# A change to a kernel

A Trainium2 kernel in raw Bass. Each change is traced through the code before it is run; then its result is given, and at the end why.

## The inputs

From the reference program:

~~~python
kernel_name = 'mk_decoder_postln_d1_seqx_r8_5469e0'
~~~

The reference program's inputs, by name, type and shape:

~~~text
x: float32 [16, 64, 512]
ctx_4096: float32 [16, 64, 512]
L0_attn_Wq: float32 [512, 512]
L0_attn_Wk: float32 [512, 128]
L0_attn_Wv: float32 [512, 128]
L0_attn_Wo: float32 [512, 512]
L0_xattn_Wq: float32 [512, 64]
L0_xattn_Wkv: float32 [1024, 64]
L0_xattn_Wout: float32 [64, 512]
L0_xattn_b_out: float32 [64]
L0_xattn_g: float32 [1, 64, 1]
L0_ffn_gate_w: float32 [16, 512]
L0_ffn_bias: float32 [16]
L0_ffn_Wg: float32 [16, 256, 512]
L0_ffn_Wu: float32 [16, 256, 512]
L0_ffn_Wd: float32 [16, 512, 256]
L0_ffn_Sg: float32 [256, 512]
L0_ffn_Su: float32 [256, 512]
L0_ffn_Sd: float32 [512, 256]
~~~

## The kernel

This version passes the check below. Parts that the changes do not touch are left out, as marked.

~~~python
from contextlib import ExitStack
import concourse.bass as bass
import concourse.mybir as mybir
import numpy as np
F32, F16, BF16, U32 = mybir.dt.float32, mybir.dt.float16, mybir.dt.bfloat16, mybir.dt.uint32
ALU = mybir.AluOpType
ACT = mybir.ActivationFunctionType
AX = mybir.AxisListType
B, S, H = 16, 64, 512
PAIRS = B // 2
HC = H // 128
NHQ, NHKV, D = 32, 8, 16
REP = NHQ // NHKV
NKV = NHKV * D
XH, XD = 8, 64
E, TOPK, I = 16, 4, 256
# ... lines 17 to 28 left out
def due(count):
    return not isinstance(count, int) or count > 0
def decoder_layer(nc, d):
    ctx = ExitStack()
    with ctx:
        def sb(name, shape, dt=F32):
            return ctx.enter_context(nc.sbuf_tensor(name, shape, dt))
        pairs_stack = ExitStack()
        def sb_pairs(name, shape, dt=F32):
            return pairs_stack.enter_context(nc.sbuf_tensor(name, shape, dt))
        def sem(name):
            return ctx.enter_context(nc.semaphore(name))
# ... lines 41 to 48 left out
        before = sb("before", [128, E, E])
# ... lines 50 to 61 left out
        xwq_h = sb_pairs("xwq_h", [128, H], F16)
        xwq_l = sb_pairs("xwq_l", [128, H], F16)
        xwk_h = sb_pairs("xwk_h", [128, H], F16)
        xwk_l = sb_pairs("xwk_l", [128, H], F16)
        wv_in = sb_pairs("wv_in", [XD, XH, XD])
        wout_in = sb_pairs("wout_in", [XD, XH, XD])
        pbd = sb_pairs("pbd", [128, XH, 2, XD])
        pmean = sb_pairs("pmean", [128, XH])
        xvec = sb_pairs("xvec", [128, 2 + XD])
# ... lines 71 to 98 left out
        xs = sb_pairs("xs", [128, 2, H], F16)
# ... lines 100 to 105 left out
        m_t = sb_pairs("m_t", [128, 4, 2, XD])
        qmx = sb_pairs("qmx", [128, 8, XH])
        qsum = sb_pairs("qsum", [128, 8, XH])
        qrec = sb_pairs("qrec", [128, 8, XH])
        q_e = sb_pairs("q_e", [128, 2, H])
# ... lines 111 to 131 left out
        pk = ctx.enter_context(nc.psum_tensor("pk", [128, 1024], F32))
        px = ctx.enter_context(nc.psum_tensor("px", [128, 1024], F32))
        pgu = pk[:].rearrange("p (i c) -> p i c", i=2)
        py = px[:].rearrange("p (i c) -> p i c", i=2)
# ... lines 136 to 145 left out
        s_kmm, s_kmax, s_kexp, s_ktr, s_kts = (sem(n) for n in ("s_kmm", "s_kmax", "s_kexp", "s_ktr", "s_kts"))
        s_kx, s_kxs, s_m, s_krec, s_mts = (sem(n) for n in ("s_kx", "s_kxs", "s_m", "s_krec", "s_mts"))
        s_qmm, s_qmax, s_qsub, s_qexp, s_qsum, s_qrec = (sem(n) for n in ("s_qmm", "s_qmax", "s_qsub", "s_qexp", "s_qsum", "s_qrec"))
        s_qnorm, s_qtr, s_xq = (sem(n) for n in ("s_qnorm", "s_qtr", "s_xq"))
# ... lines 150 to 179 left out
        def q_runs(j, u, lag, own, prev):
            return own if u - 2 - lag >= 0 else prev
        def k_tile(j, u):
            return (j + 1, u - 1) if u >= 1 else (j, 7)
        def k_runs(u, attend, own):
            return attend if u >= 1 else own
# ... lines 186 to 190 left out
        with nc.Block() as block:
# ... lines 192 to 247 left out
            def _(pe):
# ... lines 249 to 292 left out
                    if b == 0:
                        pe.wait_ge(s_bias, j + 1)
                    else:
                        pe.wait_ge(s_aexp, 2 * j + 1)
                    for g in range(4):
                        pe.matmul(pa[:, 256 * g:256 * g + 256], pick_g[:, g, :], bias_t[:, 256 * b:256 * b + 256],
                                  start=(g % 2 == 0), stop=False)
                    for i in range(2):
                        for half in range(2):
                            g, rows = 2 * half + i, slice(64 * half, 64 * half + 64)
                            mm = pe.matmul(pa[:, 256 * g:256 * g + 256], kbd[rows, b, 2 * i:2 * i + 2].rearrange("p i m -> p (i m)"),
                                           q_t[rows, b].rearrange("p r q -> p (r q)"), start=False, stop=(i == 1))
                    mm.then_inc(s_sct, 1)
                def weigh_values(j, b):
                    lo = 1024 - 1024 * b
                    pe.wait_ge(s_aexp, 2 * j + b + 1)
                    for gp in range(4):
                        pe.matmul(pa[32 * gp:32 * gp + 32, lo:lo + 256],
                                  vbd[:, b, gp].rearrange("p g d -> p (g d)"), prob_t[:, b, gp, :], start=True, stop=True)
                    for gp in range(4):
                        mm = pe.matmul(pa[32 * gp:32 * gp + 32, lo + 256:lo + 512], ones_gd[:], prob_t[:, b, gp, :],
                                       start=True, stop=True)
                    mm.then_inc(s_pv, 1)
                def out_proj(j):
                    pe.wait_ge(s_ot, j + 1)
                    for r in range(REP):
                        mm = pe.matmul(pa[:, 1024:1536], o_t[:, r].rearrange("p b q -> p (b q)"), wo[:, r, :],
                                       start=(r == 0), stop=(r == REP - 1))
                    mm.then_inc(s_wo, 1)
                def setup():
                    pe.wait_ge(s_wraw, 16 * len(RAW))
                    for h in range(XH):
                        for b in range(2):
                            mm = pe.matmul(pf[64 * b:64 * b + 64, 64 * h:64 * h + 64], wv_in[:, h, :], wout_in[:, h, :],
                                           start=True, stop=True)
                    mm.then_inc(s_setp, 1)
                def start():
                    pe.wait_ge(s_wl, 2)
                    qkv(0)
                    setup()
                    pe.wait_ge(s_const, 16 * len(CONSTS))
                    pe.wait_ge(s_setv, SETM)
                    pe.wait_ge(s_seta, SETA)
                    pe.wait_ge(s_setg, SETG)
                def k_product(j, u):
                    b, dt = u // 4, u % 4
                    if dt == 0:
                        pe.wait_ge(s_cl, 2 * j + b + 1)
                    if due(8 * j + u):
                        pe.wait_ge(s_kexp, 8 * j + u)
                    pe.matmul(pk[:, 0:512], xwk_h[:, 128 * dt:128 * dt + 128], cs[:, b, :], start=True, stop=False)
                    pe.matmul(pk[:, 0:512], xwk_l[:, 128 * dt:128 * dt + 128], cs[:, b, :], start=False,
                              stop=True).then_inc(s_kmm, 1)
                def k_turn(j, u):
                    pe.wait_ge(s_kexp, 8 * j + u + 1)
                    if due(8 * j + u):
                        pe.wait_ge(s_kts, 8 * j + u)
                    for t in range(4):
                        mm = pe.transpose(pk[:, 512 + 128 * t:640 + 128 * t], k_e[:, u % 2, 128 * t:128 * t + 128], ident[:])
                    mm.then_inc(s_ktr, 1)
                def k_contract(j):
                    pe.wait_ge(s_kts, 8 * j + 8)
                    pe.wait_ge(s_ld_ct, 16 * (j + 1))
                    if due(j):
                        pe.wait_ge(s_mts, j)
                    else:
                        pe.wait_ge(s_setv, SETV)
                    if due(j - 1):
                        pe.wait_ge(s_score, j - 1)
                    for t in range(4):
                        for b in range(2):
                            mm = pe.matmul(pf[64 * b:64 * b + 64, :], ctxt_st[:, t, 64 * b:64 * b + 64], k_t[:, b, t, :],
                                           start=(t == 0), stop=(t == 3))
                    mm.then_inc(s_kx, 1)
                def k_matrix(j):
                    pe.wait_ge(s_kxs, j + 1)
                    if due(j):
                        pe.wait_ge(s_vln, j)
                    for h in range(XH):
                        p = 64 * (h % 2)
# ... lines 373 to 386 stand in the diff
                    if due(8 * j + u):
                        pe.wait_ge(s_xq, 8 * j + u)
                    for t in range(4):
                        mm = pe.transpose(px[:, 512 + 128 * t:640 + 128 * t], q_e[:, u % 2, 128 * t:128 * t + 128], ident[:])
                    mm.then_inc(s_qtr, 1)
                def final(j, own):
                    pe.wait_ge(s_mts, j + 1)
                    if own:
                        pe.wait_ge(s_kxs, j + 2)
                    elif due(j):
                        pe.wait_ge(s_score, j)
                    pe.wait_ge(s_xq, 8 * j + 8)
                    for t in range(4):
                        for b in range(2):
                            mm = pe.matmul(pf[64 * b:64 * b + 64, :], m_t[:, t, b, :], x_q[:, b, t, :],
                                           start=(t == 0), stop=(t == 3))
                    mm.then_inc(s_fin, 1)
                def variance(j):
                    pe.wait_ge(s_osq, j + 1)
                    pe.matmul(pf[:], onesbd[:], osq[:], start=True, stop=True).then_inc(s_var, 1)
                def turn_x2(j, own):
                    pe.wait_ge(s_ln2, 4 * j + 4)
                    if own:
                        pe.wait_ge(s_mts, j + 2)
                    pe.wait_ge(s_vln, j + 1)
                    for c in range(HC):
                        mm = pe.transpose(pf[:, 128 * c:128 * c + 128], x2_st[:, 128 * c:128 * c + 128], ident[:])
                    mm.then_inc(s_x2t, 1)
                def gate(j):
                    pe.wait_ge(s_xfl, j + 1)
                    pe.wait_ge(s_xfh, j + 1)
                    parts = [(xf_h, gw_h), (xf_h, gw_l), (xf_l, gw_h), (xf_l, gw_l)]
                    for i, (x, w) in enumerate(parts):
                        for c in range(HC):
                            mm = pe.matmul(pf[:, 0:E], x[:, bass.ds(j, 1), c, :].rearrange("p o t -> p (o t)"), w[:, c, :],
                                           start=(i == 0 and c == 0), stop=(i == 3 and c == HC - 1))
                    mm.then_inc(s_gate, 1)
                def iteration(j, attend, own, prev, older):
                    for u in range(8):
                        qj, qu = q_tile(j, u, 0)
                        tj, tu = q_tile(j, u, 2)
                        au = a_unit(j, u)
                        if q_runs(j, u, 2, own, prev):
                            q_turn(tj, tu)
                        if attend:
                            k_product(j + 1, u)
                        if k_runs(u, attend, own):
                            k_turn(*k_tile(j, u))
                        if attend and au == 6:
# ... lines 436 to 442 stand in the diff
                            k_contract(j)
                        if own and u == 6:
                            k_matrix(j)
                        if prev and u == 7:
                            turn_x2(j - 1, own)
                        if prev and u == 5:
                            variance(j - 1)
                        if prev and u == 4:
                            final(j - 1, own)
                        if attend:
                            if u == 0 and follows(j):
                                qkv(j + 1)
                            if au == 1:
                                turn_qk(j + 1)
                            if au in (2, 3):
                                scores(j + 1, au - 2)
                            if au in (4, 5):
                                scores_t(j + 1, au - 4)
                            if au == 7:
                                out_proj(j + 1)
                        if older and u == 0:
                            gate(j - 2)
                walk(pe, start, iteration)
            @block.scalar
            def _(act):
                def split_x(j):
                    act.wait_ge(s_ld_xt, 16 * (j + 1))
                    if due(j):
                        act.wait_ge(s_qkv, j)
                    act.activation(xt_h[:], xt_st[:], ACT.Copy).then_inc(s_xh, 1)
                def values(j):
                    act.wait_ge(s_rope, 4 * j + 3)
                    if due(j):
                        act.wait_ge(s_pv, j)
                    for b in range(2):
                        for g in range(2):
                            act.activation(vbd[64 * g:64 * g + 64, b, :, g, :],
                                           pa[64 * b:64 * b + 64, 640:768].rearrange("p (a g d) -> p a g d", a=4, g=2)[:, :, g, :],
                                           ACT.Copy, scale=1 / WS).then_inc(s_vbd, 1)
                def q_out(j):
                    act.wait_ge(s_qkt, j + 1)
                    if due(2 * j):
                        act.wait_ge(s_sct, 2 * j)
                    act.activation(q_t[:].rearrange("p b r q -> p r b q"),
                                   pa[:, 1024:1536].rearrange("p (r b q) -> p r b q", r=REP, b=2), ACT.Copy).then_inc(s_qts, 1)
                def shift_out(j):
                    act.wait_ge(s_sht, j + 1)
                    act.activation(bias_t[64:128, :], pa[64:128, 1024:1536], ACT.Copy).then_inc(s_bias, 1)
                def a_exp(j, b):
                    act.wait_ge(s_sct, 2 * j + b + 1)
                    if due(2 * j - 1 + b):
                        act.wait_ge(s_pv, 2 * j - 1 + b)
                    act.activation(prob_t[:, b].rearrange("p g c -> p (g c)"), pa[:, 0:1024],
                                   ACT.Exp, scale=D ** -0.5).then_inc(s_aexp, 1)
                def a_total(j):
                    act.wait_ge(s_pv, 2 * j + 2)
                    if due(j):
                        act.wait_ge(s_ot, j)
                    act.activation(arec[:].rearrange("p (b c) -> p b c", b=2), BACK[:, :, 256:512], ACT.Ln).then_inc(s_aln, 1)
                    act.wait_ge(s_aln, j + 1)
                    act.activation(arec[:], arec[:], ACT.Exp, scale=-1.0).then_inc(s_arec, 1)
                def root1(j):
                    act.wait_ge(s_ln1, 4 * j + 3)
                    act.activation(ln1[:], mv1[:, 1:2], ACT.Ln, bias=eps[:]).then_inc(s_rs1, 1)
                    act.wait_ge(s_rs1, 2 * j + 1)
                    act.activation(rstd1[:], ln1[:], ACT.Exp, scale=-0.5).then_inc(s_rs1, 1)
                def split_c(j, b):
                    act.wait_ge(s_ld_c, 16 * (j + 1))
                    if due(8 * j - 4 + 4 * b):
                        act.wait_ge(s_kmm, 8 * j - 4 + 4 * b)
                    act.activation(cs[64 * b:64 * b + 64, b, :], ctx_st[64 * b:64 * b + 64, :], ACT.Copy).then_inc(s_ch, 1)
                def split_x1(j, b):
                    act.wait_ge(s_ln1, 4 * j + 4)
                    if due(8 * j - 4 + 4 * b):
                        act.wait_ge(s_qmm, 8 * j - 4 + 4 * b)
                    act.activation(xs[64 * b:64 * b + 64, b, :],
                                   xres[64 * b:64 * b + 64, bass.ds(j, 1), :].rearrange("p o h -> p (o h)"),
                                   ACT.Copy).then_inc(s_x1h, 1)
                def k_exp(j, u):
                    b, dt = u // 4, u % 4
# ... lines 523 to 528 left out
                    act.activation(k_e[:, u % 2, :], pk[:, 0:512], ACT.Exp, bias=kmx[:, u:u + 1], scale=-1.0,
                                   accum_out=ksum[:, dt, b:b + 1]).then_inc(s_kexp, 1)
                def k_out(j, u):
# ... lines 532 to 536 left out
                    act.activation(k_t[:, b, :, 128 * dt:128 * dt + 128],
                                   pk[:, 512:1024].rearrange("p (t c) -> p t c", t=4), ACT.Copy).then_inc(s_kts, 1)
# ... lines 539 to 543 left out
                def q_exp(j, u):
                    act.wait_ge(s_qsub, 8 * j + u + 1)
                    act.activation(q_e[:, u % 2, :], q_e[:, u % 2, :], ACT.Exp, scale=1 / WS).then_inc(s_qexp, 1)
                def q_tout(j, u):
                    b, nt = u // 4, u % 4
# ... lines 549 to 552 left out
                    act.activation(x_q[:, b, :, 128 * nt:128 * nt + 128],
                                   px[:, 512:1024].rearrange("p (t c) -> p t c", t=4), ACT.Copy).then_inc(s_xq, 1)
# ... lines 555 to 578 left out
                def setup():
                    act.wait_ge(s_wraw, 16 * len(RAW))
                    act.activation(xwq_h[:], xw_in[:, 0, :], ACT.Copy, scale=WS).then_inc(s_seta, 1)
# ... lines 582 to 588 left out
                def iteration(j, attend, own, prev, older):
                    for u in range(8):
                        qj, qu = q_tile(j, u, 0)
                        tj, tu = q_tile(j, u, 2)
# ... lines 593 to 595 left out
                        if attend and au == 1:
                            values(j + 1)
                        if own and u == 1:
                            split_x1(j, 0)
                        if attend and au == 2:
                            q_out(j + 1)
                        if attend and au == 4:
# ... lines 603 to 605 left out
                        if q_runs(j, u, 2, own, prev):
                            q_tout(tj, tu)
                        if k_runs(u, attend, own):
                            k_out(*k_tile(j, u))
                        if prev:
# ... lines 611 to 614 left out
                        if own and u == 0:
                            root1(j)
                        if attend:
                            k_exp(j + 1, u)
                        if q_runs(j, u, 0, own, prev):
                            q_exp(qj, qu)
                        if attend == 2 and u == x_unit(j):
# ... lines 622 to 624 left out
                        if attend and u == 0:
                            split_c(j + 1, 1)
                        if own:
                            if u == 2:
                                split_x1(j, 1)
                            if u == 1:
                                kx_out(j)
                        if prev and u == 4:
                            if not due(j - 1):
                                act.wait_ge(s_setv, SETV)
                            centre(j - 1)
                        if attend:
                            if au in (4, 5):
                                a_exp(j + 1, au - 4)
                            if au == 6:
                                a_total(j + 1)
                        if attend == 2 and u == 6:
                            split_c(j + 2, 0)
                act.preload_act_table_set("natural_log_exp_and_others")
                act.wait_ge(s_wqkv, 16)
                for c in range(0, HC, 2):
                    act.activation(wqkv_h[:, c:c + 2, :], w_in[:, c:c + 2, :], ACT.Copy, scale=WS).then_inc(s_wh, 1)
                walk(act, start, iteration)
            @block.vector
            def _(dve):
                def rotate(j):
                    dve.wait_ge(s_qkv, j + 1)
                    if due(j):
                        dve.wait_ge(s_qkt, j)
                    qk = pa[:, 0:H + NKV].rearrange("p (a b c) -> p a b c", b=2, c=8)
                    n = NHQ + NHKV
                    dve.tensor_tensor(qk_cos[:].rearrange("p a b c -> p a (b c)"), qk.rearrange("p a b c -> p a (b c)"),
                                      rope[:, 0, :].unsqueeze(1).to_broadcast([128, n, 16]), ALU.mult).then_inc(s_rope, 1)
                    for half in range(2):
                        dve.tensor_tensor(qk_sin[:, :, half, :], qk[:, :, 1 - half, :],
                                          rope[:, 1, 8 * half:8 * half + 8].unsqueeze(1).to_broadcast([128, n, 8]),
                                          ALU.mult).then_inc(s_rope, 1)
                    dve.wait_ge(s_rope, 4 * j + 3)
                    dve.tensor_tensor(qk_cos[:], qk_cos[:], qk_sin[:], ALU.add).then_inc(s_rope, 1)
                def key_blocks(j):
                    dve.wait_ge(s_qkt, j + 1)
                    if due(2 * j):
                        dve.wait_ge(s_sct, 2 * j)
                    dve.tensor_tensor(kbd[:],
                                      pa[:, 768:896].rearrange("p (b m) -> p b m", b=2).unsqueeze(2).to_broadcast([128, 2, 4, S]),
                                      kmask[:].unsqueeze(1).unsqueeze(3).to_broadcast([128, 2, 4, S]), ALU.mult).then_inc(s_kbd, 1)
                def a_max(j, b):
                    dve.wait_ge(s_sc, 2 * j + b + 1)
                    if b == 0:
                        if due(2 * j):
                            dve.wait_ge(s_shift, 2 * j)
                    dve.tensor_reduce(amax[:, b, :], pa[:, 0:1024].rearrange("p (g m) -> p g m", m=S), AX.X, ALU.max).then_inc(s_amax, 1)
                def a_shift(j):
                    hi = shift[:, :, 64:72, :].rearrange("p b c r -> p b (c r)")
                    lo = shift[:, :, 96:104, :].rearrange("p b c r -> p b (c r)")
                    dve.wait_ge(s_amax, 2 * j + 2)
                    if due(j):
                        dve.wait_ge(s_sht, j)
                    dve.tensor_scalar(hi, amax[:], -1.0, None, ALU.mult).then_inc(s_shift, 1)
                    dve.wait_ge(s_shift, 2 * j + 1)
                    dve.scalar_tensor_tensor(lo, amax[:], -1.0, hi, ALU.mult, ALU.subtract).then_inc(s_shift, 1)
                def o_norm(j):
                    dve.wait_ge(s_arec, j + 1)
                    if due(j):
                        dve.wait_ge(s_wo, j)
                    dve.tensor_tensor(o_t[:].rearrange("p r b q -> p b r q"),
                                      BACK[:, :, 0:256].rearrange("p b (r q) -> p b r q", r=REP),
                                      arec[:].rearrange("p (b r q) -> p b r q", r=REP, b=2), ALU.mult).then_inc(s_ot, 1)
                def norm1_stats(j):
                    dve.wait_ge(s_wo, j + 1)
                    dve.wait_ge(s_ld_x, 16 * (j + 1))
                    dve.tensor_tensor(y1[:], pa[:, 1024:1536], x_st[:], ALU.add).then_inc(s_ln1, 1)
                    dve.wait_ge(s_ln1, 4 * j + 1)
                    dve.bn_stats(st1[:], y1[:]).then_inc(s_ln1, 1)
                    dve.wait_ge(s_ln1, 4 * j + 2)
                    dve.memset(pause[:], 0.0)
                    dve.bn_aggr(mv1[:], st1[:]).then_inc(s_ln1, 1)
                def norm1(j):
                    dve.wait_ge(s_rs1, 2 * j + 2)
                    dve.tensor_scalar(xres[:, bass.ds(j, 1), :].rearrange("p o h -> p (o h)"), y1[:], mv1[:, 0:1], rstd1[:],
                                      ALU.subtract, ALU.mult).then_inc(s_ln1, 1)
                def k_max(j, u):
                    dve.wait_ge(s_kmm, 8 * j + u + 1)
# ... lines 708 to 721 stand in the diff
                    dve.tensor_reduce(qsum[:, u, :], q_e[:, u % 2, :].rearrange("p (h d) -> p h d", d=XD), AX.X,
                                      ALU.add).then_inc(s_qsum, 1)
                    dve.wait_ge(s_qsum, 8 * j + u + 1)
                    if due(8 * j - 7 + u):
                        dve.wait_ge(s_qnorm, 8 * j - 7 + u)
                    dve.reciprocal(qrec[:, u, :], qsum[:, u, :]).then_inc(s_qrec, 1)
                def k_sums(j):
                    dve.wait_ge(s_kexp, 8 * j + 8)
                    if due(j):
                        dve.wait_ge(s_mts, j)
                    dve.reciprocal(krec[:], ksum[:]).then_inc(s_krec, 1)
                def m_out(j):
                    dve.wait_ge(s_m, j + 1)
                    dve.wait_ge(s_krec, j + 1)
                    if due(j):
                        dve.wait_ge(s_fin, j)
                    dve.scalar_tensor_tensor(m_t[:].rearrange("p t b o -> p (t b) o"),
                                             pf[:].rearrange("p (g o) -> p g o", o=XD), XD ** -0.5,
                                             krec[:].rearrange("p t b -> p (t b)").unsqueeze(2).to_broadcast([128, 8, XD]),
                                             ALU.mult, ALU.mult).then_inc(s_mts, 1)
                def norm2_stats(j):
                    dve.wait_ge(s_rst, j + 1)
                    dve.scalar_tensor_tensor(y2[:], oc[:], xvec[:, 1:2], ort[:], ALU.mult, ALU.mult).then_inc(s_ln2, 1)
                    dve.wait_ge(s_ln2, 4 * j + 1)
                    dve.tensor_tensor(y2[:], y2[:], xres[:, bass.ds(j, 1), :].rearrange("p o h -> p (o h)"),
                                      ALU.add).then_inc(s_y2, 1)
                    dve.wait_ge(s_y2, j + 1)
                    dve.bn_stats(st2[:], y2[:]).then_inc(s_ln2, 1)
                    dve.wait_ge(s_ln2, 4 * j + 2)
                    dve.memset(pause[:], 0.0)
                    dve.bn_aggr(mv2[:], st2[:]).then_inc(s_ln2, 1)
                def norm2(j):
                    dve.wait_ge(s_rs2, 2 * j + 2)
                    if due(j):
                        dve.wait_ge(s_x2st, j)
                    dve.tensor_scalar(x2_st[:], y2[:], mv2[:, 0:1], rstd2[:], ALU.subtract, ALU.mult).then_inc(s_ln2, 1)
                def x2t_lo(j):
                    dve.wait_ge(s_xfh, j + 1)
                    dve.tensor_tensor(xf_l[:, bass.ds(j, 1)].rearrange("p o c t -> p (o c t)"), pf[:],
                                      xf_h[:, bass.ds(j, 1)].rearrange("p o c t -> p (o c t)"), ALU.subtract).then_inc(s_xfl, 1)
                def setup():
                    dve.wait_ge(s_const, 16 * len(CONSTS))
                    dve.tensor_copy(mask_q[:], mask_q_in).then_inc(s_setv, 1)
                    dve.tensor_copy(mask_k[:], mask_k_in).then_inc(s_setv, 1)
                    dve.wait_ge(s_wraw, 16 * len(RAW))
                    dve.tensor_reduce(bmean[:], xvec[:, 2:2 + XD], AX.X, ALU.add).then_inc(s_setv, 1)
                    dve.wait_ge(s_seta, SETA)
                    for raw, hi, lo in ((xw_in[:, 0, :], xwq_h[:], xwq_l[:]), (gw_in[:], gw_h[:], gw_l[:])):
                        dve.scalar_tensor_tensor(lo, raw, WS, hi, ALU.mult, ALU.subtract).then_inc(s_setv, 1)
                    dve.scalar_tensor_tensor(xwk_l[:], xw_in[:, 1, :], -1.0, xwk_h[:], ALU.mult, ALU.subtract).then_inc(s_setv, 1)
                def setup_values():
                    dve.wait_ge(s_setp, 1)
                    dve.tensor_reduce(pmean[:], pf[:].rearrange("p (h o) -> p h o", o=XD), AX.X, ALU.add).then_inc(s_setv, 1)
                    dve.scalar_tensor_tensor(bc[:], bmean[:], -1 / XD, xvec[:, 0:1], ALU.mult, ALU.add).then_inc(s_setv, 1)
                    dve.wait_ge(s_setv, 12)
                    dve.tensor_scalar(pmean[:], pmean[:], 1 / XD, None, ALU.mult).then_inc(s_setv, 1)
                    dve.wait_ge(s_setv, 14)
                    for b in range(2):
                        rows = slice(64 * b, 64 * b + 64)
                        dve.tensor_tensor(pbd[rows, :, b, :], pf[rows, :].rearrange("p (h o) -> p h o", o=XD),
                                          pmean[rows, :].unsqueeze(2).to_broadcast([64, XH, XD]), ALU.subtract).then_inc(s_setv, 1)
                def start():
                    setup()
                    rotate(0)
                    setup_values()
                    dve.wait_ge(s_setv, SETM)
                def iteration(j, attend, own, prev, older):
                    for u in range(8):
                        qj, qu = q_tile(j, u, 0)
                        tj, tu = q_tile(j, u, 1)
# ... lines 792 to 798 stand in the diff
                        if own and u == 0:
                            k_sums(j)
# ... lines 801 to 807 stand in the diff
                            norm2(j - 1)
                        if own and u == 0:
                            norm1(j)
                        if attend:
                            if u == 0 and follows(j):
                                rotate(j + 1)
                            if au == 1:
                                key_blocks(j + 1)
                            if au in (2, 3):
                                a_max(j + 1, au - 2)
                            if au == 3:
                                a_shift(j + 1)
                            if au == 7:
                                norm1_stats(j + 1)
                        if prev and u == 5:
                            norm2_stats(j - 1)
                dve.memset(vbd[:], 0.0).then_inc(s_setv, 1)
                dve.memset(zero[:], 0.0).then_inc(s_setv, 1)
                dve.memset(pbd[:], 0.0).then_inc(s_setv, 1)
                dve.memset(eps[:], EPS).then_inc(s_setv, 1)
                dve.memset(shift[:], 0.0).then_inc(s_setv, 1)
                for c in range(0, HC, 2):
                    dve.wait_ge(s_wh, c // 2 + 1)
                    dve.scalar_tensor_tensor(wqkv_l[:, c:c + 2, :], w_in[:, c:c + 2, :], WS, wqkv_h[:, c:c + 2, :],
                                             ALU.mult, ALU.subtract).then_inc(s_wl, 1)
                walk(dve, start, iteration)
            @block.gpsimd
            def _(pool):
                def setup():
                    pool.wait_ge(s_const, 16 * len(CONSTS))
                    pool.tensor_copy(identb[:], ident[:]).then_inc(s_setg, 1)
                    pool.tensor_copy(pick_g[:], pick_in).then_inc(s_setg, 1)
                    pool.tensor_copy(bias_t[0:64, :], bias_in[0:64, :]).then_inc(s_setg, 1)
                def q_norm(j, u):
                    pool.wait_ge(s_qrec, 8 * j + u + 1)
                    q = q_e[:, u % 2, :].rearrange("p (h d) -> p h d", d=XD)
                    pool.tensor_tensor(q, q, qrec[:, u, :].unsqueeze(2).to_broadcast([128, XH, XD]),
                                       ALU.mult).then_inc(s_qnorm, 1)
                def keep_x2(j):
                    pool.wait_ge(s_ln2, 4 * j + 4)
                    pool.wait_ge(s_x2t, j + 1)
                    pool.tensor_copy(xres[:, bass.ds(j, 1), :].rearrange("p o h -> p (o h)"), x2_st[:]).then_inc(s_x2st, 1)
                def split_x(j):
                    pool.wait_ge(s_ld_xt, 16 * (j + 1))
                    pool.wait_ge(s_xh, j + 1)
                    if due(j):
                        pool.wait_ge(s_qkv, j)
                    pool.tensor_tensor(xt_l[:], xt_st[:], xt_h[:], ALU.subtract).then_inc(s_xl, 1)
                def split_c(j, b):
                    pool.wait_ge(s_ch, 2 * j + b + 1)
                    if due(8 * j - 4 + 4 * b):
                        pool.wait_ge(s_kmm, 8 * j - 4 + 4 * b)
                    pool.tensor_tensor(cs[64 - 64 * b:128 - 64 * b, b, :], ctx_st[64 * b:64 * b + 64, :],
                                       cs[64 * b:64 * b + 64, b, :], ALU.subtract).then_inc(s_cl, 1)
                def split_x1(j, b):
                    pool.wait_ge(s_x1h, 2 * j + b + 1)
                    if due(8 * j - 4 + 4 * b):
                        pool.wait_ge(s_qmm, 8 * j - 4 + 4 * b)
                    pool.tensor_tensor(xs[64 - 64 * b:128 - 64 * b, b, :],
                                       xres[64 * b:64 * b + 64, bass.ds(j, 1), :].rearrange("p o h -> p (o h)"),
                                       xs[64 * b:64 * b + 64, b, :], ALU.subtract).then_inc(s_x1l, 1)
                def start():
                    split_x(0)
                    setup()
                    pool.wait_ge(s_setg, SETG)
                    split_c(0, 0)
                    pool.wait_ge(s_cl, 1)
                def iteration(j, attend, own, prev, older):
                    for u in range(8):
                        tj, tu = q_tile(j, u, 1)
                        if attend and u == 1:
                            pool.wait_ge(s_cl, 2 * j + 4)
                        if own and u in (2, 3):
                            pool.wait_ge(s_x1l, 2 * j + u - 1)
                        if attend == 2 and u == 7:
                            pool.wait_ge(s_cl, 2 * j + 5)
                        if q_runs(j, u, 1, own, prev):
                            q_norm(tj, tu)
                        if own or attend:
                            if u < 3:
                                if due(8 * j + u - 2):
                                    pool.wait_ge(s_qnorm, 8 * j + u - 2)
                        if attend and u == 0:
# ... lines 891 to 893 left out
                        if own and u in (1, 2):
                            split_x1(j, u - 1)
                        if attend == 2:
# ... lines 897 to 953 left out
        earlier = sb("earlier", [128, E, E])
# ... lines 955 to 984 left out
        GU = [pk[:, 0:512], pk[:, 512:1024], px[:, 0:512], px[:, 512:1024]]
        gate_t = pk[:].rearrange("p (i c) -> p i c", i=2)[:, :, 0:BLOCK]
        up_t = px[:].rearrange("p (i c) -> p i c", i=2)[:, :, 0:BLOCK]
# ... lines 988 to 990 left out
        with nc.Block() as block:
# ... lines 992 to 1260 left out
            def _(dve):
# ... lines 1262 to 1268 left out
                def route(part):
# ... lines 1270 to 1288 left out
                    if part == 1:
                        step(dve.tensor_reduce(total[:], top[:, :, 0:TOPK], AX.X, ALU.add))
# ... lines 1291 to 1299 left out
                        step(dve.tensor_reduce(begin[:], earlier[:], AX.X, ALU.add))
                        step(dve.tensor_tensor(end[:], begin[:], blocks[:], ALU.add))
                        step(dve.tensor_scalar(by_pair[:], count[:, 0:BLOCKS // 2], 2.0, end[:, E - 1:E], ALU.mult, ALU.is_lt))
                        step(dve.tensor_reduce(pairs_f[:], by_pair[:], AX.X, ALU.add))
# ... lines 1304 to 1307 left out
                        step(dve.tensor_reduce(row_f[:], owner[:], AX.X, ALU.add))
# ... lines 1309 to 1311 left out
                    if part == 2:
# ... lines 1313 to 1315 left out
                        step(dve.tensor_reduce(slot[:], pick[:], AX.X, ALU.add))
# ... lines 1317 to 1465 left out
def layouts(i):
# ... lines 1467 to 1474 left out
    b, g = i["L0_xattn_b_out"], i["L0_xattn_g"].reshape(XD)
# ... lines 1476 to 1495 left out
    return {
# ... lines 1497 to 1505 left out
        "wv": c(xwkv[H:].reshape(XH, XD, XD).transpose(1, 0, 2)),
        "wout": c(i["L0_xattn_Wout"].T.reshape(XH, XD, XD).transpose(1, 0, 2)),
        "xvec": c(np.concatenate([dup(b[:, None]), dup(g[:, None]), np.broadcast_to(b, (128, XD))], 1)),
# ... lines 1509 to 1527 left out
~~~

## The check

Each version is built for the chip and then run in the instruction-level simulator with its race detector on. The run must end, and the outputs must be finite and agree with the reference within bounds. A version can fail by a data race, a semaphore race, a deadlock, NaN or inf, wrong values, a read of memory that it has not written, or a refusal by the build. The simulator fills memory that was never written with NaN and refuses most reads of bytes that still belong to an earlier tile.

## Change 1, to the kernel above

~~~diff
--- before.py
+++ after.py
@@ -373,14 +373,19 @@
                         mm = pe.matmul(pf[p:p + 64, 128 * (h // 2):128 * (h // 2) + 128], kx[:, 64 * h:64 * h + 64],
                                        pbd[:, h].rearrange("p b o -> p (b o)"), start=True, stop=True)
                     mm.then_inc(s_m, 1)
-                def q_product(j, u):
+                def q_product(j, u, two):
                     b, nt = u // 4, u % 4
+                    out = (pk if two and u % 2 else px)[:, 0:512]
                     if nt == 0:
                         pe.wait_ge(s_x1l, 2 * j + b + 1)
-                    if due(8 * j + u):
+                    if two and (j, u) != (PAIRS - 2, 6):
+                        pe.wait_ge(s_qsub, 8 * j + u - 1)
+                    elif due(8 * j + u):
                         pe.wait_ge(s_qsub, 8 * j + u)
-                    pe.matmul(px[:, 0:512], xs[:, b, 128 * nt:128 * nt + 128], xwq_h[:], start=True, stop=False)
-                    pe.matmul(px[:, 0:512], xs[:, b, 128 * nt:128 * nt + 128], xwq_l[:], start=False,
+                    if two and (j, u) == (PAIRS - 2, 7):
+                        pe.wait_ge(s_kexp, 8 * PAIRS)
+                    pe.matmul(out, xs[:, b, 128 * nt:128 * nt + 128], xwq_h[:], start=True, stop=False)
+                    pe.matmul(out, xs[:, b, 128 * nt:128 * nt + 128], xwq_l[:], start=False,
                               stop=True).then_inc(s_qmm, 1)
                 def q_turn(j, u):
                     pe.wait_ge(s_qnorm, 8 * j + u + 1)
@@ -436,7 +441,7 @@
                             weigh_values(j + 1, 0)
                             weigh_values(j + 1, 1)
                         if q_runs(j, u, 0, own, prev):
-                            q_product(qj, qu)
+                            q_product(qj, qu, not attend)
                         if attend and au == 4:
                             turn_shift(j + 1)
                         if own and u == 1:
@@ -708,14 +713,16 @@
                     if due(8 * j - 7 + u):
                         dve.wait_ge(s_kexp, 8 * j - 7 + u)
                     dve.tensor_reduce(kmx[:, u:u + 1], pk[:, 0:512], AX.X, ALU.min).then_inc(s_kmax, 1)
-                def q_max(j, u):
-                    q = px[:, 0:512].rearrange("p (h d) -> p h d", d=XD)
+                def q_source(u, two):
+                    return (pk if two and u % 2 else px)[:, 0:512].rearrange("p (h d) -> p h d", d=XD)
+                def q_max(j, u, two):
                     dve.wait_ge(s_qmm, 8 * j + u + 1)
-                    dve.tensor_reduce(qmx[:, u, :], q, AX.X, ALU.max).then_inc(s_qmax, 1)
+                    dve.tensor_reduce(qmx[:, u, :], q_source(u, two), AX.X, ALU.max).then_inc(s_qmax, 1)
+                def q_less(j, u, two):
                     dve.wait_ge(s_qmax, 8 * j + u + 1)
                     if due(8 * j + u - 1):
                         dve.wait_ge(s_qtr, 8 * j + u - 1)
-                    dve.tensor_tensor(q_e[:, u % 2, :].rearrange("p (h d) -> p h d", d=XD), q,
+                    dve.tensor_tensor(q_e[:, u % 2, :].rearrange("p (h d) -> p h d", d=XD), q_source(u, two),
                                       qmx[:, u, :].unsqueeze(2).to_broadcast([128, XH, XD]), ALU.subtract).then_inc(s_qsub, 1)
                 def q_total(j, u):
                     dve.wait_ge(s_qexp, 8 * j + u + 1)
@@ -792,7 +799,7 @@
                         au = a_unit(j, u)
                         if older and u == 0:
                             x2t_lo(j - 2)
-                        if q_runs(j, u, 1, own, prev):
+                        if attend and q_runs(j, u, 1, own, prev):
                             q_total(tj, tu)
                         if attend and au == 7:
                             o_norm(j + 1)
@@ -801,7 +808,11 @@
                         if attend:
                             k_max(j + 1, u)
                         if q_runs(j, u, 0, own, prev):
-                            q_max(qj, qu)
+                            q_max(qj, qu, not attend)
+                        if not attend and q_runs(j, u, 1, own, prev):
+                            q_total(tj, tu)
+                        if q_runs(j, u, 0, own, prev):
+                            q_less(qj, qu, not attend)
                         if own and u == 6:
                             m_out(j)
                         if prev and u == 6:
~~~

### Trace

1. The hunks, in order.
 - PE `q_product` gains `two`. Its target is `(pk if two and u % 2 else px)[:, 0:512]`. In two mode it waits on `s_qsub` one lower, except at `(PAIRS - 2, 6)`, and waits on `s_kexp` for 64 at `(PAIRS - 2, 7)`.
 - The PE call passes `not attend`.
 - DVE `q_max` splits into `q_max` (PSUM reduce into `qmx`) and `q_less` (subtract into `q_e`). Both read through `q_source(u, two)`.
 - DVE `q_total` stays first when attending. Otherwise it moves between `q_max` and `q_less`.

2. When is two mode on? PAIRS = 8. `k_product(j + 1, u)` runs under `attend`, so attention for pairs 0..7 means j = -1..6. `own` covers 0..7 and `prev` covers 1..8. `walk` and `q_tile` are left out. `q_runs` uses `u - 2 - lag >= 0`, which puts tile (j, u-2) at lag 0 for u >= 2 and (j-1, u+6) before that. Two mode is then j = 7: u = 0 gives (6,6), u = 1 gives (6,7), u = 2..7 gives (7,0)..(7,5). At j = 8, u = 0 and 1 give (7,6) and (7,7). The constants `(PAIRS - 2, 6)` and `(PAIRS - 2, 7)` are exactly the first two of these tiles. Whether `j` is a plain int there rests on `walk`, which is unseen; a register `j` would only be expected in attending trips, where `two` is False and short-circuits the comparison.

3. Do PE and DVE pick the same bank? Both use `two and u % 2` with the tile's own u, and both get `not attend` in the same trip. (6,6) is on px, (6,7) on pk, (7,0) on px, (7,1) on pk, and (7,7) on pk. They agree.

4. Is each bank free before it is rewritten? Number the tiles n = 8j+u; `s_qsub` reaches n+1 after tile n.
 - n = 54, px: the last px user is n = 53 in single mode. The `elif` branch waits for 54, so tile 53 is done.
 - n = 55, pk: waits for 54, plus `s_kexp` >= 64.
 - n = 56, px: waits for 55, which is tile 54 finished.
 - n = 57, pk: waits for 56, which is tile 55 finished.
 - n = 60, px: waits for 59, tile 58 finished. n = 63, pk: waits for 62, tile 61 finished.
 
 `q_less` follows `dve.wait_ge(s_qmax, 8 * j + u + 1)`, so `s_qsub` also covers the read by `q_max`. Each case closes.

5. Are the old readers of pk[:, 0:512] finished at n = 55? They are `k_max(7,7)` on DVE and `k_exp(7,7)` on ACT. `s_kexp` counts one per tile, 64 in all, from `k_exp(j + 1, u)` at j = -1..6. The value 64 is reachable and is the last increment. `k_exp` uses `bias=kmx[:, u:u + 1]`, produced by `k_max`; its waits are in left-out lines. On the printed lines, DVE also issues `k_max(7,7)` before the `q_less` for tile 53, behind which n = 55 waits for 54. DVE is strict FIFO, as the Trainium skill page on PSUM states, though that alone is not the proof of completion across engines. The needed `s_kmax` wait lies in ACT lines that the diff does not touch, and its data dependence is unchanged.

6. Bank conflicts. pk is 1024 fp32 per partition, two banks of 512. `k_turn(7,7)` at j = 7, u = 0 writes pk[:, 512:1024] and `k_out` reads it: the second bank. `q_turn` uses px[:, 512:1024], also a second bank. While PE fills px's first bank, DVE may read pk's first bank. The Trainium skill's PSUM page has collisions per bank and quadrant, so different banks are clean. `start=True` clears bits only in its own 2 KiB bank, so no neighbour loses accumulation. The output is 512 fp32, exactly one bank.

7. Could the moved `q_total` deadlock? Run j = 7.
 - u = 0, DVE: `q_max(6,6)` needs `s_qmm` 55. PE reaches that after `q_turn(6,4)`, whose norm comes from Pool at j = 6, u = 7, and after `k_turn(7,7)`. Then `q_total(6,5)` needs `q_exp(6,5)`, issued at ACT's preceding unit. `q_less(6,6)` needs `s_qtr` 53, which is `q_turn(6,4)`. All are free.
 - u = 1, DVE: `q_max(6,7)` needs PE's product, behind `q_turn(6,5)`. That needs Pool's `q_norm(6,5)` at u = 0, whose `qrec` came from DVE's u = 0. Fine. Then `q_total(6,6)` needs `q_exp(6,6)` on ACT at u = 0.

8. The tighter case is u = 2. `q_max(7,0)` now precedes `q_total(6,7)`. The product (7,0) needs `s_x1l` 15, from Pool `split_x1(7, 0)` at u = 1, which sits behind Pool's `q_norm(6,6)`. That needs `q_total(6,6)`, done in DVE's u = 1, not in u = 2. `norm1(7)` ran in DVE's u = 0, and ACT's half is at u = 1. Pool's u = 2 wait is `s_x1l` 2*7+1 = 15, the same increment. There is no cycle.

9. Middle trip, u = 4: product (7,2) follows `q_turn(7,0)`, whose norm is Pool's u = 3 work fed by DVE's u = 3. `q_less(7,2)` waits for `s_qtr` 57, `q_turn(7,0)`, issued before the product. `final(6)` waits for `s_xq` 56, ACT's tile (6,7) at u = 3. ACT's u = 4 work may wait for `final(6)`, but nothing PE needs earlier in u = 4 depends on it. Trip j = 8: u = 0 totals (7,5), u = 1 totals (7,6), and u = 2 totals (7,7) with no new max. `q_total` and its chain reach 64.

10. SBUF hazards from the new order. `q_less(n)` writes `q_e[:, n % 2]` while `q_total(n-1)` touches the other half. Old contents of tile n-2 are released by `s_qtr` >= n-1. `qmx[:, u]` was last read by tile n-8, far behind `s_qsub` n-1. `qsum` and `qrec` keep their waits. Is the looser `s_qmm` relied on elsewhere? `split_x1` uses it only to free `xs`, which the matmuls themselves read, so it stays valid.

11. Besides `q_max`, the move crosses `k_sums` only (`o_norm` and `k_max` need `attend`). `k_sums(7)` waits for `s_kexp` 64 and `s_mts` 7, neither fed by `q_total` of the same trip. When attending, the sequence `q_total`, `q_max`, `q_less` equals the old one.

12. Legality: DVE reads one PSUM operand and `qmx` from SBUF, as before with another bank. Semaphores keep one incrementing engine each, and no new increment is added. pk and px in the second `nc.Block()` come after the first block ends.

13. No fault is found. The riskiest new access is the product (6,7) into pk[:, 0:512]. It is closed by `pe.wait_ge(s_kexp, 8 * PAIRS)`, and its reuse by `pe.wait_ge(s_qsub, 8 * j + u - 1)`. What remains open is the unseen `walk`, `q_tile` and the `k_exp` waits. The forecast is a pass.

Verdict before the run: it passes the check (chance of passing: 90 in 100).

### Result

The version passed the check.

## Why change 1 passed

A near version failed with a data race:

~~~text
PsumBankConflict: PSUM bank conflict (core 0): PE WRITE(px) and the earlier DVE READ(px) both use PSUM bank 6, partitions 0-31, and nothing orders them: the earlier instruction is DVE instruction #466 and engine PE is only synchronized with DVE instructions through #464.
Prior Instruction I-3395 : DVE TensorTensor wait:S[s_qtr]>=52 out=[dt.float32@q_e_set+512:[[1024, 128], [1, 512]]] in=[dt.float32@px_set:[[1024, 128], [1, 512]], dt.float32@qmx_set+40:[[64, 128], [1, 8], [0, 64]]] op=AluOpType.subtract  update:S[s_qsub]++1
[cut]
~~~

From that version to this one:

~~~diff
--- before.py
+++ after.py
@@ -379,5 +379,5 @@
                     if nt == 0:
                         pe.wait_ge(s_x1l, 2 * j + b + 1)
-                    if two:
+                    if two and (j, u) != (PAIRS - 2, 6):
                         pe.wait_ge(s_qsub, 8 * j + u - 1)
                     elif due(8 * j + u):
~~~

The fragile place is the switch from one bank to two. In single mode every tile uses `px[:, 0:512]`; with `two` set, even tiles use px and odd tiles use pk. "Wait one lower" is therefore right only when the preceding tile is in the other bank.

That fails once. Tile (6,6), number 54, is the first with `two`, and tile (6,5), number 53, was still in px. `if two and (j, u) != (PAIRS - 2, 6):` sends tile 54 to `elif due(8 * j + u):`, which waits for `s_qsub` 54, so the subtract of tile 53 is done.

The near version had `if two:` and waited for 53, which covers only tile 52. Its message names a DVE subtract with `wait:S[s_qtr]>=52`, output `q_e_set+512` and input `qmx_set+40`. Those are 8·6+5−1 = 52, the odd half, and u = 5 at eight values each: tile (6,5). The PE write is likely the product of (6,6).

Tile 55 enters pk, whose last single-mode reader is covered by `pe.wait_ge(s_kexp, 8 * PAIRS)`, 64. PE has already waited for the same value in `k_turn(7, 7)` one unit earlier, so this wait states the need but adds no order. From tile 56 on, waiting for n−1 covers tile n−2 in the same bank. The wait values come from the code; that engines must not meet in one bank and quadrant comes from the message and the Trainium skill's PSUM page.

On a chip. No chip run of this version is shown, and a pass in the simulator leaves that open.

The trace in hindsight. The forecast was right. Step 4 decided it: for n = 54 it took the `elif` branch, waited for 54 and named tile 53 as the last px user, which is the pair that the near version's message shows.

The recounted values agree: `s_kexp` 64, `s_qmm` 55, `s_qtr` 53 and 57, `s_x1l` 15, `s_xq` 56.

Step 2 rested on the left-out `walk` and `q_tile`, and step 5 on left-out waits in `k_exp`. The pass settles, for the checker, that the exception at `(PAIRS - 2, 6)` takes effect and that moving `q_total` causes no deadlock. It does not test the exception at `(PAIRS - 2, 7)`, because `k_turn(7, 7)` has already waited for `s_kexp` 64. Steps 5 and 13 credit the new wait without noting this. A version without the `s_kexp` wait was not run.

To carry over. When a kernel changes from one PSUM bank to two alternating ones and relaxes the reuse wait by one, work out by tile number who last read each bank at the first tile of the new mode. That tile can still need the old, stricter wait, and the newly borrowed bank needs a wait for its former readers.
